# A change to a kernel

A Trainium2 kernel in raw Bass. Each change is traced through the code before it is run; then its result is given, and at the end why.

## The inputs

From the reference program:

~~~python
kernel_name = 'mk_prb_d1_jaxref_r8_32df17'
~~~

The reference program's inputs, by name, type and shape:

~~~text
L0_attn_x: float32 [8, 1024, 128]
L0_attn_W_off: float32 [128, 64]
L0_attn_b_off: float32 [64]
L0_attn_W_attn: float32 [128, 32]
L0_attn_b_attn: float32 [32]
L0_attn_W_out: float32 [128, 128]
L0_attn_b_out: float32 [128]
L0_ffn_router_w: float32 [8, 128]
L0_ffn_expert_bias: float32 [8]
L0_ffn_w1: float32 [8, 256, 128]
L0_ffn_w3: float32 [8, 256, 128]
L0_ffn_w2: float32 [8, 128, 256]
L0_ffn_sw1: float32 [2, 256, 128]
L0_ffn_sw3: float32 [2, 256, 128]
L0_ffn_sw2: float32 [2, 128, 256]
~~~

## The kernel

This version passes the check below. Parts that the changes do not touch are left out, as marked.

~~~python
from contextlib import ExitStack
import numpy as np
import concourse.bass as bass
from concourse import mybir
ALU = mybir.AluOpType
ACT = mybir.ActivationFunctionType
AX = mybir.AxisListType
F32 = mybir.dt.float32
F16 = mybir.dt.float16
I32 = mybir.dt.int32
I16 = mybir.dt.int16
U32 = mybir.dt.uint32
P = 128
BATCH, SEQ = 8, 1024
TOK = BATCH * SEQ
NT = TOK // P
BLK = 512
TPB = BLK // P
NB = TOK // BLK
HEADS, POINTS = 8, 4
HP = HEADS * POINTS
E, NSH, HID = 8, 2, 256
NE = E + NSH
NPAIR = E * (E - 1) // 2
PROJ = 2 * HP + E
RING = 4
ROUTED = -(-((TOK + NPAIR * (P - 1)) // P) // RING) * RING
SLOTS = ROUTED * P
ROWW = 132
CWA, CWB, TOKW = 128, 129, 130
XS = 4096.0
WS = 64.0
EPS = 1e-5
LO16, HI16 = 16, 8
GRP = 8
NG = HP // GRP
W1, W3, W2 = 0, HID, 2 * HID
WCOL = 3 * HID
def constants():
# ... lines 40 to 61 left out
        "token": token.astype(np.int32),
        "pad_row": pad,
        "ones32": np.ones((P, P), f32),
    }
def past(t, k):
    return not isinstance(t, int) or t >= k
def pipeline(eng, total, unroll, peel, parts):
    last = max(lag for lag, _ in parts)
    for s in range(unroll * peel):
        for lag, part in parts:
            if s >= lag:
                part((s - lag) // unroll, (s - lag) % unroll)
    with eng.Fori(peel, total // unroll) as g:
        for r in range(unroll):
            for lag, part in parts:
                part(g + (r - lag) // unroll, (r - lag) % unroll)
    for s in range(total, total + last):
        for lag, part in parts:
            if s - lag < total:
                part((s - lag) // unroll, (s - lag) % unroll)
def layer_kernel(nc, x, wall, wproj, bproj, w_out, b_out, const, out, sorted_rows, y_rows):
    with ExitStack() as ctx:
        def sb(name, shape, dt):
            return ctx.enter_context(nc.sbuf_tensor(name, shape, dt))
        def sem(name):
            return ctx.enter_context(nc.semaphore(name))
        pA = ctx.enter_context(nc.psum_tensor("pA", [P, 2, 512], F32))
        pB = ctx.enter_context(nc.psum_tensor("pB", [P, 2, 512], F32))
        pY = ctx.enter_context(nc.psum_tensor("pY", [P, 2, 512], F32))
        pV = ctx.enter_context(nc.psum_tensor("pV", [P, 2, 512], F32))
        base = sb("base", [P, NT, P], F32)
        rows = sb("rows", [P, NT, ROWW], I32)
        xT = sb("xT", [P, NB, 2, BLK], F16)
        whi = sb("whi", [P, NE, WCOL], F16)
        wlo = sb("wlo", [P, NE, WCOL], F16)
        wraw = sb("wraw", [P, 2, WCOL], F32)
        proj = sb("proj", [P, NT, PROJ], F32)
        wp_raw = sb("wp_raw", [P, PROJ], F32)
        wp = sb("wp", [P, 2, PROJ], F16)
        bp = sb("bp", [P, PROJ], F32)
        wo = sb("wo", [P, P], F32)
# ... lines 103 to 106 left out
        silu, hf = units[:, 0:2, :], units[:, 2:4, :]
        xs = units[:, 0:2, :].rearrange("p r (j c) -> p r j c", j=TPB)
        h_hi = sb("h_hi", [P, 4, 512], F16)
        h_lo = sb("h_lo", [P, 4, 512], F16)
# ... lines 111 to 117 left out
        rt = sb("rt", [P, 12, NT], F32)
# ... lines 119 to 127 left out
        seg16 = sb("seg16", [P, NPAIR], F16)
        segi = sb("segi", [P, 2, NPAIR], I32)
        slot = sb("slot", [P, NT], I32)
        tab16 = sb("tab16", [P, 2], F16)
        tab_scr = sb("tab_scr", [P, 2, NPAIR], F32)
        tab_f = sb("tab_f", [P, 2], F32)
        experts = sb("experts", [1, 2, P], I32)
        weight = sb("weight", [P, NT * HP], F32)
        wmax = free_hi[:, NT * HP:].rearrange("p (k g) -> p k g", k=2)
        fl16 = [a[:].rearrange("p u c -> p (u c)") for a in (h_hi, h_lo)]
        idx = free_lo[:, NT * HP:].bitcast(I16)
        ilo = sb("ilo", [P, NT * HP], I16)
        ihi = sb("ihi", [P, NT * HP], I16)
        table = sb("table", [P, BATCH, 2, HI16 * GRP], F16)
        proj_row = proj[:].rearrange("p t c -> p (t c)")
        hot = proj_row[:, 0:2048].bitcast(F16).rearrange("p (g b h) -> p g b h", b=LO16, h=GRP)
        aw = proj_row[:, 2048:4096].rearrange("p (g a h) -> p g a h", a=HI16, h=GRP)
        attn = sb("attn", [P, 8], F32)
        xr = (wraw[:].rearrange("p r c -> p (r c)")[:, 0:RING * ROWW].bitcast(I32)
              .rearrange("p (r w) -> p r w", r=RING))
        meta = sb("meta", [P, RING, 4], I32)
        xrT = xT[:, 0].rearrange("p s (r c) -> p (s r) c", c=2 * P)
        ya = xT[:, 1].rearrange("p s c -> p (s c)").bitcast(F32)[:, 0:2 * P].rearrange("p (r c) -> p r c", c=P)
        yt = sb("yt", [P, RING, P], F32)
        vscr = yt[:].rearrange("p (t r) c -> p t (r c)", t=2)
        tsel = yt[:].rearrange("p r c -> p (r c)").bitcast(F16).rearrange("p (g c) -> p g c", g=BATCH * 2)
        yidx = sb("yidx", [P, RING], I32)
        y_all = rows[:, :, 0:P].bitcast(F32)
        rows16 = rows[:].bitcast(F16)
        rows32 = rows[:].bitcast(F32)
        xr16 = xr.bitcast(F16)
        meta32 = meta[:].bitcast(F32)
        pA16, pV16 = pA[:].bitcast(F16), pV[:].bitcast(F16)
        x_in = [sem("x_in0"), sem("x_in1")]
        w_in = [sem("w_in0"), sem("w_in1")]
        const_in = sem("const_in")
        pad_out = sem("pad_out")
        w_split_hi = sem("w_split_hi")
        w_split = sem("w_split")
        wp_hi = sem("wp_hi")
        small_split = sem("small_split")
        pool_go = sem("pool_go")
# ... lines 170 to 215 left out
        d_meta = sem("d_meta")
        d_xt = sem("d_xt")
        d_l1 = sem("d_l1")
        d_silu = sem("d_silu")
        d_hf = sem("d_hf")
        d_hi = sem("d_hi")
        d_lo = sem("d_lo")
        d_l2 = sem("d_l2")
        d_ya = sem("d_ya")
        d_y = sem("d_y")
        d_out = [sem(f"d_out{r}") for r in range(RING)]
        y_in = [sem(f"y_in{r}") for r in range(4)]
        fin = sem("fin")
        out_done = sem("out_done")
        n_const = len(const) + 4
# ... lines 231 to 237 left out
        def _(sp):
            for dst, src in [(wp_raw[:], wproj), (bp[:], bproj), (wo[:], w_out), (bo_raw[:], b_out)] + [
                    (c[k] if k == "pair_ids" else c[k][:], const[k]) for k in const]:
                sp.dma_start(dst, src).then_inc(const_in, 16)
            for r in range(2):
                sp.dma_start(wraw[:, r, :], wall[r]).then_inc(w_in[r], 16)
            for r in range(2):
                sp.dma_start(base_blk[:, r, :], x_blk[r]).then_inc(x_in[r], 16)
            with sp.Fori(1, NB // 2) as b:
                for r in range(2):
                    sp.wait_ge(x_in[r], 16 * b)
                    sp.dma_start(base_blk[:, bass.ds(2 * b + r, 1), :],
                                 x_blk[bass.ds(2 * b + r, 1)].rearrange("o p w -> p o w")).then_inc(x_in[r], 16)
            sp.wait_ge(const_in, 16 * n_const)
            sp.dma_start(sorted_rows.rearrange("(t p) w -> p t w", p=P),
                         c["pad_row"][:].unsqueeze(1).broadcast_to([P, ROUTED, ROWW])).then_inc(pad_out, 16)
            with sp.Fori(1, NE // 2) as g:
                for r in range(2):
                    sp.wait_ge(w_split, 2 * g + r - 1)
                    sp.dma_start(wraw[:, r, :], wall[bass.ds(2 * g + r, 1)].rearrange("o p w -> p (o w)")
                                 ).then_inc(w_in[r], 16)
            sp.wait_ge(sorted_in, 16 * NT)
            for r in range(RING):
                sp.dma_start(xr[:, r, :], sorted_tiles[r]).then_inc(d_in[r], 16)
            with sp.Fori(1, ROUTED // RING) as g:
                for r in range(RING):
                    sp.wait_ge(d_turn, RING * g + (r + 1 - RING))
                    sp.wait_ge(d_meta, RING * g + (r + 1 - RING))
                    sp.dma_start(xr[:, r, :], sorted_tiles[bass.ds(RING * g + r, 1)].rearrange("o p w -> p (o w)")
                                 ).then_inc(d_in[r], 16)
            for r in range(RING):
                sp.wait_ge(d_out[r], 16 * (ROUTED // RING))
            for r in range(4):
                sp.dma_start(y_all[:, TPB * r:TPB * r + TPB, :], y_blk[r]).then_inc(y_in[r], 16)
            with sp.Fori(1, NB // 4) as q:
                for r in range(4):
                    sp.wait_ge(y_in[r], 16 * q)
                    sp.dma_start(y_all[:, bass.ds(16 * q + 4 * r, TPB), :],
                                 y_blk[bass.ds(4 * q + r, 1)].rearrange("o p j c -> p (o j) c")).then_inc(y_in[r], 16)
        @block.tensor
        def _(pe):
            pe.wait_ge(const_in, 16 * n_const)
            pe.matmul(pY[:, 1, 0:P], c["ones32"][:], wo[:], start=True, stop=True).then_inc(csum_done, 1)
            def turn(g, r):
                i = 2 * g + r
                pe.wait_ge(rows_lo, i + 1)
                if past(i, 2):
                    pe.wait_ge(xt_ready, i - 1)
                for bank, off in ((pA, 0), (pB, P)):
                    for j in range(TPB):
                        mm = pe.matmul(bank[:, r, j * P:(j + 1) * P],
                                       rows16[:, bass.ds(TPB * i + j, 1), off:off + P].rearrange("p o c -> p (o c)"),
                                       c["ident"][:], start=True, stop=True)
                mm.then_inc(turned, 1)
            def project(g, r):
                i = 2 * g + r
                pe.wait_ge(xt_ready, i + 1)
                if past(i, 2):
                    pe.wait_ge(proj_read, i - 1)
                for j in range(TPB):
                    for m, (s, w) in enumerate(((0, 0), (0, 1), (1, 0), (1, 1))):
                        mm = pe.matmul(pV[:, r, j * PROJ:(j + 1) * PROJ],
                                       xT[:, bass.ds(i, 1), s, j * P:(j + 1) * P].rearrange("p o c -> p (o c)"),
                                       wp[:, w, :], start=(m == 0), stop=(m == 3))
                mm.then_inc(proj_done, 1)
# ... lines 303 to 317 left out
            def first_products(b, u):
                n, x, h = 8 * b + u, (u // 2) % 2, u % 2
                if past(n, 2):
                    pe.wait_ge(hf_done, n - 1)
                xi = lambda s: xT[:, bass.ds(2 * b + u // 4, 1), s, :].rearrange("p o c -> p (o c)")
                for bank, col in ((pA, W1), (pB, W3)):
                    w = slice(col + h * P, col + (h + 1) * P)
                    pe.matmul(bank[:, u % 2, :], whi[:, x, w], xi(0), start=True, stop=False)
                    pe.matmul(bank[:, u % 2, :], whi[:, x, w], xi(1), start=False, stop=False)
                    mm = pe.matmul(bank[:, u % 2, :], wlo[:, x, w], xi(0), start=False, stop=True)
                mm.then_inc(l1, 1)
            def second_products(b, u):
# ... lines 330 to 334 left out
                for j in range(TPB):
# ... lines 336 to 339 left out
                    for m, (hid, wt) in enumerate(((h_hi, whi), (h_hi, wlo), (h_lo, whi))):
                        mm = pe.matmul(o, hid[:, u % 4, t], wt[:, x, w], start=False,
                                       stop=(u % 4 == 3 and m == 2), skip_group_check=True)
                mm.then_inc(l2, 1)
            def attention(b, u):
                r = u // 2
                if u % 2 == 0:
# ... lines 347 to 350 left out
                    for k in range(8):
                        mm = pe.transpose(pV16[:, 0, k * P:(k + 1) * P],
                                          hot[:, 8 * r + k, :, :].rearrange("p b h -> p (b h)"), c["ident"][:])
                    mm.then_inc(hot_turned, 1)
                else:
                    pe.wait_ge(hotT_ready, 4 * b + r + 1)
                    if past(8 * b + u, 2):
                        pe.wait_ge(v_read, 4 * b + r)
                    for k in range(8):
                        for s in range(2):
                            mm = pe.matmul(pV[:, 1, k * 64:(k + 1) * 64], hotT[:, r % 2, k * P:(k + 1) * P],
                                           table[:, bass.ds(b, 1), s, :].rearrange("p o c -> p (o c)"),
                                           start=(s == 0), stop=(s == 1))
                    mm.then_inc(v_done, 1)
            pe.wait_ge(w_split, NE)
            pe.wait_ge(small_split, 2)
            pe.wait_ge(experts_ready, 1)
            pe.wait_ge(table_ready, 1)
            pipeline(pe, 4 * NB, 8, 1, [(0, first_products), (0, attention), (2, second_products)])
            pe.wait_ge(y_read, NB)
            pe.wait_ge(v_read, 4 * BATCH)
            def expert(k, t):
                return pe.value_load(experts[0:1, k, bass.ds(t, 1)], min_val=NSH, max_val=NE - 1)
            def r_turn(g, r):
                t = RING * g + r
                pe.wait_ge(d_in[r], 16 * (g + 1))
                if past(t, 2):
                    pe.wait_ge(d_xt, t - 1)
                for s in range(2):
                    mm = pe.transpose(pV16[:, r % 2, s * P:(s + 1) * P], xr16[:, r, s * P:(s + 1) * P], c["ident"][:])
                mm.then_inc(d_turn, 1)
            def r_first(g, r):
                t = RING * g + r
                pair = [expert(k, t) for k in range(2)]
                pe.wait_ge(d_xt, t + 1)
                if past(t, 2):
                    pe.wait_ge(d_hf, t - 1)
                for k, e in enumerate(pair):
                    for bank, col in ((pA, W1), (pB, W3)):
                        for h in range(2):
                            o = bank[:, r % 2, (2 * k + h) * P:(2 * k + h + 1) * P]
                            w = slice(col + h * P, col + (h + 1) * P)
                            hi = whi[:, bass.ds(e, 1), w].rearrange("p o c -> p (o c)")
                            lo = wlo[:, bass.ds(e, 1), w].rearrange("p o c -> p (o c)")
                            pe.matmul(o, hi, xrT[:, r, 0:P], start=True, stop=False)
                            pe.matmul(o, hi, xrT[:, r, P:2 * P], start=False, stop=False)
                            mm = pe.matmul(o, lo, xrT[:, r, 0:P], start=False, stop=True)
                mm.then_inc(d_l1, 1)
            def r_second(g, r):
                t = RING * g + r
                pair = [expert(k, t) for k in range(2)]
                pe.wait_ge(d_lo, t + 1)
                if past(t, 2):
                    pe.wait_ge(d_y, t - 1)
                for k, e in enumerate(pair):
                    for h in range(2):
                        w = slice(W2 + h * P, W2 + (h + 1) * P)
                        for m, (hid, wt) in enumerate(((h_hi, whi), (h_hi, wlo), (h_lo, whi))):
                            mm = pe.matmul(pY[:, r % 2, k * P:(k + 1) * P],
                                           hid[:, r, (2 * k + h) * P:(2 * k + h + 1) * P],
                                           wt[:, bass.ds(e, 1), w].rearrange("p o c -> p (o c)"),
                                           start=(h == 0 and m == 0), stop=(h == 1 and m == 2))
                mm.then_inc(d_l2, 1)
            pipeline(pe, ROUTED, RING, 2, [(0, r_turn), (1, r_first), (3, r_second)])
        @block.scalar
        def _(act):
            act.wait_ge(const_in, 16 * n_const)
            nc.scalar.activation(wp[:, 0, :], wp_raw[:], ACT.Copy, scale=WS).then_inc(wp_hi, 1)
            act.wait_ge(bo_zero, 1)
            def split_high(g, r):
                act.wait_ge(w_in[r], 16 * (g + 1))
                nc.scalar.activation(whi[:, bass.ds(2 * g + r, 1), :].rearrange("p o c -> p (o c)"),
                                     wraw[:, r, :], ACT.Copy, scale=WS).then_inc(w_split_hi, 1)
            nc.scalar.activation(bo[0:1, 0, :], bo_raw[:], ACT.Copy, scale=WS).then_inc(wp_hi, 1)
            for r in range(NSH):
                split_high(0, r)
            act.wait_ge(var_ready, 1)
            nc.scalar.activation(st[:, 5, :], st[:, 4, :], ACT.Sqrt).then_inc(root_ready, 1)
            def rows_high(g, r):
                i = 2 * g + r
                act.wait_ge(xs_ready, i + 1)
                nc.scalar.copy(rows16[:, bass.ds(TPB * i, TPB), 0:P], xs[:, r, :, :]).then_inc(rows_hi, 1)
            def turned_copy(g, r):
                i = 2 * g + r
                act.wait_ge(turned, i + 1)
                for s, bank in enumerate((pA, pB)):
                    a = nc.scalar.copy(xT[:, bass.ds(i, 1), s, :].rearrange("p o c -> p (o c)"), bank[:, r, :])
                a.then_inc(xt_ready, 1)
            pipeline(act, NB, 2, 2, [(0, rows_high), (1, turned_copy)])
            act.wait_ge(gap_ready, 1)
            nc.scalar.activation(rt[:, 5, :], rt[:, 4, :], ACT.Exp).then_inc(gap_exp, 1)
            act.wait_ge(logit_ready, 1)
            nc.scalar.activation(weight[:], weight[:], ACT.Exp).then_inc(logit_exp, 1)
# ... lines 444 to 447 left out
            def silu_unit(b, u):
                n = 8 * b + u
                act.wait_ge(l1, n + 1)
                if past(n, 2):
                    act.wait_ge(hf_done, n - 1)
                nc.scalar.activation(silu[:, u % 2, :], pA[:, u % 2, :], ACT.Silu,
                                     scale=1 / (XS * WS)).then_inc(silu_done, 1)
            def hi_unit(b, u):
                n = 8 * b + u
                act.wait_ge(hf_done, n + 1)
                if past(n, 4):
                    act.wait_ge(l2, n - 3)
                nc.scalar.copy(h_hi[:, u % 4, :], hf[:, u % 2, :]).then_inc(hi_done, 1)
            def hot_copy(b, u):
                if u % 2 == 0:
                    r = u // 2
                    act.wait_ge(hot_turned, 4 * b + r + 1)
                    if past(8 * b + u, 3):
                        act.wait_ge(v_done, 4 * b + r - 1)
                    nc.scalar.copy(hotT[:, r % 2, :], pV16[:, 0, :]).then_inc(hotT_ready, 1)
            pipeline(act, 4 * NB, 8, 1, [(0, silu_unit), (0, hot_copy), (1, hi_unit)])
            act.wait_ge(hf_done, 4 * NB)
            act.wait_ge(l2, 4 * NB)
            def r_xt(g, r):
                t = RING * g + r
                act.wait_ge(d_turn, t + 1)
                if past(t, RING):
                    act.wait_ge(d_l1, t - RING + 1)
                nc.scalar.copy(xrT[:, r, :], pV16[:, r % 2, 0:2 * P]).then_inc(d_xt, 1)
            def r_silu(g, r):
                t = RING * g + r
                act.wait_ge(d_l1, t + 1)
                if past(t, 2):
                    act.wait_ge(d_hf, t - 1)
                nc.scalar.activation(silu[:, r % 2, :], pA[:, r % 2, :], ACT.Silu,
                                     scale=1 / (XS * WS)).then_inc(d_silu, 1)
            def r_hi(g, r):
                t = RING * g + r
                act.wait_ge(d_hf, t + 1)
                if past(t, RING):
                    act.wait_ge(d_l2, t - RING + 1)
                nc.scalar.copy(h_hi[:, r, :], hf[:, r % 2, :]).then_inc(d_hi, 1)
            def r_ya(g, r):
                t = RING * g + r
                act.wait_ge(d_l2, t + 1)
                act.wait_ge(d_meta, t + 1)
                if past(t, 2):
                    act.wait_ge(d_y, t - 1)
                nc.scalar.activation(ya[:, r % 2, :], pY[:, r % 2, 0:P], ACT.Copy,
                                     scale=meta32[:, r, 0:1]).then_inc(d_ya, 1)
            pipeline(act, ROUTED, RING, 2, [(0, r_xt), (1, r_silu), (2, r_hi), (4, r_ya)])
            with act.Fori(0, NB) as i:
                act.wait_ge(fin, i + 1)
                act.dma_start(out_blk[bass.ds(i, 1)].rearrange("o p w -> p (o w)"),
                              base_blk[:, bass.ds(i, 1), :].rearrange("p o w -> p (o w)")).then_inc(out_done, 16)
            act.wait_ge(out_done, 16 * NB)
        @block.gpsimd
        def _(pool):
            nc.gpsimd.memset(bo[:], 0.0).then_inc(bo_zero, 1)
            nc.gpsimd.memset(rows[:, :, 2 * P // 2:ROWW], 0).then_inc(meta_init, 1)
            pool.wait_ge(const_in, 16 * n_const)
            pool.wait_ge(meta_init, 1)
            nc.gpsimd.tensor_copy(rows[:, :, TOKW:TOKW + 1], c["token"][:].unsqueeze(2)).then_inc(meta_init, 1)
            def rows_low(g, r):
                i = 2 * g + r
                pool.wait_ge(rows_hi, i + 1)
                pool.sem_inc(pool_go, 1)
                nc.gpsimd.tensor_tensor(rows16[:, bass.ds(TPB * i, TPB), P:2 * P], xs[:, r, :, :],
                                        rows16[:, bass.ds(TPB * i, TPB), 0:P], ALU.subtract).then_inc(rows_lo, 1)
            pipeline(pool, NB, 2, 2, [(0, rows_low)])
            pool.wait_ge(slot_ready, 1)
            pool.wait_ge(cw_ready, 1)
            pool.wait_ge(pad_out, 16)
            for n in range(4 * NB):
                pool.indirect_dma_start(sorted_rows, bass.IndirectOffsetOnAxis(ap=slot[:, n:n + 1].bitcast(U32), axis=0),
                                        rows[:, n, :], None, bounds_check=SLOTS - 1).then_inc(sorted_in, 16)
                pool.wait_ge(hi_done, n + 1)
                nc.gpsimd.tensor_tensor(h_lo[:, n % 4, :], hf[:, n % 2, :], h_hi[:, n % 4, :],
                                        ALU.subtract).then_inc(lo_done, 1)
            def r_scatter(g, r):
                pool.wait_ge(d_y, RING * g + r + 1)
                pool.sem_inc(pool_go, 1)
                pool.indirect_dma_start(y_rows, bass.IndirectOffsetOnAxis(ap=yidx[:, r:r + 1].bitcast(U32), axis=0),
                                        yt[:, r, :], None, bounds_check=TOK - 1, oob_is_err=False).then_inc(d_out[r], 16)
            pipeline(pool, ROUTED, RING, 2, [(0, r_scatter)])
        @block.vector
        def _(dve):
            v = nc.vector
            steps = [0]
            def then(ins):
                steps[0] += 1
                ins.then_inc(dv, 1)
                dve.wait_ge(dv, steps[0])
            dve.wait_ge(csum_done, 1)
            then(v.tensor_scalar(csum[:], pY[:, 1, 0:P], 1 / XS, None, ALU.mult))
            dve.wait_ge(wp_hi, 1)
            v.scalar_tensor_tensor(wp[:, 1, :], wp_raw[:], WS, wp[:, 0, :], ALU.mult, ALU.subtract).then_inc(small_split, 1)
            dve.wait_ge(wp_hi, 2)
            v.scalar_tensor_tensor(bo[0:1, 1, :], bo_raw[:], WS, bo[0:1, 0, :], ALU.mult, ALU.subtract).then_inc(small_split, 1)
            def split_low(g, r):
                row = lambda a: a[:, bass.ds(2 * g + r, 1), :].rearrange("p o c -> p (o c)")
                dve.wait_ge(w_split_hi, 2 * g + r + 1)
                v.scalar_tensor_tensor(row(wlo), wraw[:, r, :], WS, row(whi), ALU.mult, ALU.subtract).then_inc(w_split, 1)
            for r in range(NSH):
                split_low(0, r)
            with dve.Fori(0, NB // 2) as g:
                for r in range(2):
                    dve.wait_ge(x_in[r], 16 * (g + 1))
                    for j in range(TPB):
                        t = TPB * (2 * g + r) + j
                        ins = v.bn_stats(stats[:, bass.ds(t, 1), :].rearrange("p o c -> p (o c)"),
                                         base[:, bass.ds(t, 1), :].rearrange("p o c -> p (o c)"))
                    ins.then_inc(stats_done, 1)
            dve.wait_ge(stats_done, NB)
            half = lambda k: stats[:, :, k]
# ... lines 563 to 566 left out
            then(v.tensor_tensor(st[:, 2, :], st[:, 2, :], st[:, 3, :], ALU.add))
            v.tensor_scalar(st[:, 4, :], st[:, 2, :], 1.0 / P, EPS, ALU.mult, ALU.add).then_inc(var_ready, 1)
            then(v.tensor_scalar(st[:, 0, :], st[:, 0, :], 0.5, None, ALU.mult))
            dve.wait_ge(root_ready, 1)
# ... lines 571 to 575 left out
            def normalise(g, r):
                i = 2 * g + r
                if past(i, 2):
                    dve.wait_ge(rows_lo, i - 1)
                for j in range(TPB):
                    t = TPB * i + j
                    ins = v.tensor_scalar(xs[:, r, j, :], base[:, bass.ds(t, 1), :].rearrange("p o c -> p (o c)"),
                                          st[:, 0, bass.ds(t, 1)], st[:, 7, bass.ds(t, 1)], ALU.subtract, ALU.mult)
                ins.then_inc(xs_ready, 1)
            def read_projections(g, r):
                i = 2 * g + r
                dve.wait_ge(proj_done, i + 1)
                v.scalar_tensor_tensor(proj[:, bass.ds(TPB * i, TPB), :],
                                       pV[:, r, 0:TPB * PROJ].rearrange("p (j c) -> p j c", c=PROJ), 1 / (XS * WS),
                                       bp[:].unsqueeze(1).broadcast_to([P, TPB, PROJ]),
                                       ALU.mult, ALU.add).then_inc(proj_read, 1)
            pipeline(dve, NB, 2, 2, [(0, normalise), (2, read_projections)])
            dve.wait_ge(proj_read, NB)
            logits = proj[:, :, 2 * HP:PROJ]
            wide8 = lambda a: a.unsqueeze(2).broadcast_to([P, NT, E])
            from_last = c["from_last"][:].unsqueeze(1).broadcast_to([P, NT, E])
            def largest(values, eq, score, out_max, out_rank):
                then(v.tensor_reduce(out_max, values, AX.X, ALU.max))
                then(v.tensor_tensor(eq, values, wide8(out_max), ALU.is_equal))
                then(v.tensor_tensor(score, eq, from_last, ALU.mult))
                then(v.tensor_reduce(out_rank, score, AX.X, ALU.max))
# ... lines 602 to 604 left out
            largest(r8[:, 3], r8[:, 0], r8[:, 1], rt[:, 2, :], rt[:, 3, :])
            v.tensor_tensor(rt[:, 4, :], rt[:, 2, :], rt[:, 0, :], ALU.subtract).then_inc(gap_ready, 1)
            then(v.tensor_tensor(rt[:, 6, :], rt[:, 1, :], rt[:, 3, :], ALU.max))
            then(v.tensor_tensor(rt[:, 7, :], rt[:, 1, :], rt[:, 3, :], ALU.min))
# ... lines 609 to 618 left out
            then(v.memset(seg[:, 0, :], 0.0))
            then(v.tensor_copy(seg[:, 0, 1:NPAIR], scan3[:, 0:NPAIR - 1, NT - 1]))
            v.tensor_tensor(seg16[:], scan3[:, :, NT - 1], seg[:, 0, :], ALU.subtract).then_inc(seg_ready, 1)
            dve.wait_ge(gap_exp, 1)
            then(v.tensor_scalar(rt[:, 6, :], rt[:, 5, :], 1.0, None, ALU.add))
            then(v.reciprocal(rt[:, 7, :], rt[:, 6, :]))
            then(v.tensor_scalar(rt[:, 7, :], rt[:, 7, :], 1 / WS, None, ALU.mult))
            then(v.tensor_tensor(rt[:, 8, :], rt[:, 7, :], rt[:, 5, :], ALU.mult))
            then(v.tensor_tensor(rt[:, 9, :], rt[:, 7, :], rt[:, 8, :], ALU.subtract))
            then(v.tensor_tensor(rt[:, 10, :], rt[:, 1, :], rt[:, 3, :], ALU.is_gt))
            then(v.tensor_tensor(rt[:, 9, :], rt[:, 9, :], rt[:, 10, :], ALU.mult))
            dve.wait_ge(meta_init, 2)
            then(v.tensor_tensor(rows32[:, :, CWA], rt[:, 8, :], rt[:, 9, :], ALU.add))
            v.tensor_tensor(rows32[:, :, CWB], rt[:, 7, :], rt[:, 9, :], ALU.subtract).then_inc(cw_ready, 1)
            dve.wait_ge(seg_done, 1)
            then(v.tensor_scalar(segi[:, 0, :], pY[:, 0, 32:32 + NPAIR], P - 1.0, None, ALU.add))
# ... lines 635 to 642 left out
            then(v.tensor_reduce(rt[:, 11, :], place3.rearrange("p q t -> p t q"), AX.X, ALU.add))
            v.tensor_copy(slot[:], rt[:, 11, :]).then_inc(slot_ready, 1)
            then(v.tensor_scalar(tab_scr[:, 0, :], seg[:, 3, :], c["part"][:], None, ALU.is_le))
            for k, name in enumerate(("pair_step_a", "pair_step_b")):
# ... lines 647 to 650 left out
            weight4 = weight[:].rearrange("p (t h k) -> p t h k", h=HEADS, k=POINTS)
            weight3 = weight[:].rearrange("p (g k) -> p g k", k=POINTS)
            then(v.tensor_reduce(wmax[:, 0, :].rearrange("p (t h) -> p t h", h=HEADS), att, AX.X, ALU.max))
            v.tensor_tensor(weight4, att, wmax[:, 0, :].rearrange("p (t h) -> p t h", h=HEADS).unsqueeze(3)
                            .broadcast_to([P, NT, HEADS, POINTS]), ALU.subtract).then_inc(logit_ready, 1)
            dve.wait_ge(tab_done, 1)
            v.tensor_scalar(experts[:], pY[0:1, 0, P:3 * P].rearrange("p (k t) -> p k t", k=2), float(NSH), None,
                            ALU.add).then_inc(experts_ready, 1)
            clipped, size = scratch_a, scratch_b
            whole = free_lo[:, 0:NT * HP].bitcast(I32)
            then(v.tensor_scalar(clipped.rearrange("p (t k) -> p t k", k=HP), proj[:, :, 0:HP], 127.5, -128.0,
                                 ALU.min, ALU.max))
            then(v.scalar_tensor_tensor(size, clipped, -1.0, clipped, ALU.mult, ALU.max))
# ... lines 664 to 686 left out
            for k in range(2):
                ins = v.tensor_tensor(table[:, 4 * k:4 * k + 4].rearrange("p b s c -> p (b s) c"),
                                      pV[:, k, :].rearrange("p (g c) -> p g c", g=8), same, ALU.mult)
            ins.then_inc(table_ready, 1)
            def one_hots(b, u):
                if u:
# ... lines 693 to 696 left out
                for k in range(LO16):
                    ins = v.tensor_scalar(hot[:, :, k, :], seg32(ilo), float(k), None, ALU.is_equal)
                ins.then_inc(hot_ready, 1)
                for k in range(HI16):
                    ins = v.scalar_tensor_tensor(aw[:, :, k, :], seg32(ihi), float(k), seg32(weight),
                                                 ALU.is_equal, ALU.mult)
                ins.then_inc(aw_ready, 1)
            def hf_unit(b, u):
                n = 8 * b + u
                dve.wait_ge(silu_done, n + 1)
                if past(n, 2):
                    dve.wait_ge(lo_done, n - 1)
                v.scalar_tensor_tensor(hf[:, u % 2, :], pB[:, u % 2, :], 1 / (XS * WS), silu[:, u % 2, :],
                                       ALU.mult, ALU.mult).then_inc(hf_done, 1)
            def weigh(b, u):
# ... lines 712 to 719 left out
                for t in range(2):
                    k = 2 * r + t
                    ins = v.tensor_tensor_reduce(vscr[:, t, :], pV[:, 1, t * 256:(t + 1) * 256],
                                                 aw[:, NG * k:NG * (k + 1), :, :].rearrange("p g a h -> p (g a h)"),
                                                 1.0, 0.0, ALU.mult, ALU.add, attn[:, k:k + 1])
                ins.then_inc(v_read, 1)
            def add_shared(b, u):
                if u % 4 != 3:
                    return
                i = 2 * b + u // 4
                dve.wait_ge(l2, 4 * i + 4)
                if u == 7:
                    dve.wait_ge(attn_added, b + 1)
                row = base_blk[:, bass.ds(i, 1), :].rearrange("p o w -> p (o w)")
                v.scalar_tensor_tensor(row, pY[:, u // 4, :], 1 / WS, row, ALU.mult, ALU.add).then_inc(y_read, 1)
            def add_attention(b, u):
                if u != 7:
                    return
                dve.wait_ge(v_read, 4 * b + 4)
                dve.wait_ge(y_read, 2 * b + 1)
                for k in range(8):
                    row = base[:, bass.ds(8 * b + k, 1), :].rearrange("p o c -> p (o c)")
                    ins = v.scalar_tensor_tensor(row, csum[:], attn[:, k:k + 1], row, ALU.mult, ALU.add)
                ins.then_inc(attn_added, 1)
            pipeline(dve, 4 * NB, 8, 1, [(0, one_hots), (0, hf_unit), (0, weigh), (2, add_shared), (0, add_attention)])
            dve.wait_ge(lo_done, 4 * NB)
            def r_meta(g, r):
                dve.wait_ge(d_in[r], 16 * (g + 1))
                if past(RING * g + r, RING):
                    dve.wait_ge(d_y, RING * g + r - RING + 1)
                v.tensor_copy(meta[:, r, :], xr[:, r, CWA:CWA + 4]).then_inc(d_meta, 1)
            def r_hf(g, r):
                t = RING * g + r
                dve.wait_ge(d_silu, t + 1)
                if past(t, 2):
                    dve.wait_ge(d_lo, t - 1)
                v.scalar_tensor_tensor(hf[:, r % 2, :], pB[:, r % 2, :], 1 / (XS * WS), silu[:, r % 2, :],
                                       ALU.mult, ALU.mult).then_inc(d_hf, 1)
            def r_lo(g, r):
                dve.wait_ge(d_hi, RING * g + r + 1)
                v.tensor_tensor(h_lo[:, r, :], hf[:, r % 2, :], h_hi[:, r, :], ALU.subtract).then_inc(d_lo, 1)
            def r_y(g, r):
                t = RING * g + r
                dve.wait_ge(d_ya, t + 1)
                if past(t, RING):
                    dve.wait_ge(d_out[r], 16 * g)
                v.scalar_tensor_tensor(yt[:, r, :], pY[:, r % 2, P:2 * P], meta32[:, r, 1:2], ya[:, r % 2, :],
                                       ALU.mult, ALU.add)
                v.tensor_copy(yidx[:, r:r + 1], meta[:, r, 2:3]).then_inc(d_y, 1)
            pipeline(dve, ROUTED, RING, 2, [(1, r_hf), (2, r_lo), (4, r_y), (0, r_meta)])
            dve.wait_ge(attn_added, BATCH)
            dve.wait_ge(y_read, NB)
            with dve.Fori(0, NB // 4) as q:
                for r in range(4):
                    dve.wait_ge(y_in[r], 16 * (q + 1))
                    tiles = base[:, bass.ds(4 * (4 * q + r), TPB), :]
                    v.tensor_tensor(tiles, tiles, y_all[:, bass.ds(4 * (4 * q + r), TPB), :], ALU.add).then_inc(fin, 1)
def kernel(**inputs):
    import concourse.bacc as _bacc
    from concourse.bass_utils import run_bass_kernel_spmd as _run
    a = {k.replace("L0_attn_", "").replace("L0_ffn_", "f_"): np.asarray(v) for k, v in inputs.items()}
    wproj = np.concatenate([a["W_off"][:, 0::2], a["W_attn"], a["f_router_w"].T], axis=1)
    bproj = np.concatenate([a["b_off"][0::2], a["b_attn"], a["f_expert_bias"]])
    w1 = np.concatenate([a["f_sw1"], a["f_w1"]])
    w3 = np.concatenate([a["f_sw3"], a["f_w3"]])
    w2 = np.concatenate([a["f_sw2"], a["f_w2"]])
    by_half = w2.transpose(0, 2, 1).reshape(NE, HID // P, P, P).transpose(0, 2, 1, 3).reshape(NE, P, HID)
    wall = np.concatenate([w1.transpose(0, 2, 1), w3.transpose(0, 2, 1), by_half], axis=2)
    const = constants()
    arrays = {
        "x": a["x"], "wall": wall, "wproj": wproj, "bproj": np.broadcast_to(bproj[None, :], (P, PROJ)),
        "w_out": a["W_out"], "b_out": a["b_out"][None, :],
    }
    arrays = {k: np.ascontiguousarray(v) for k, v in arrays.items()}
    arrays |= {"c_" + k: np.ascontiguousarray(v) for k, v in const.items()}
    nc = _bacc.Bacc("TRN2", target_bir_lowering=False, num_devices=1)
    dram = {k: nc.dram_tensor("in_" + k, v.shape, mybir.dt.from_np(v.dtype), kind="ExternalInput").ap()
            for k, v in arrays.items()}
    out = nc.dram_tensor("out_dram", a["x"].shape, F32, kind="ExternalOutput").ap()
    sorted_rows = nc.dram_tensor("sorted_rows", [SLOTS, ROWW], I32, kind="Internal").ap()
    y_rows = nc.dram_tensor("y_rows", [TOK, P], F32, kind="Internal").ap()
    consts = {k: dram["c_" + k] for k in const}
    layer_kernel(nc, dram["x"], dram["wall"], dram["wproj"], dram["bproj"], dram["w_out"], dram["b_out"],
                 consts, out, sorted_rows, y_rows)
    got = _run(nc, [{"in_" + k: v for k, v in arrays.items()}], core_ids=[0])
    return got.results[0]["out_dram"]
~~~

## The check

Each version is built for the chip and then run in the instruction-level simulator with its race detector on. The run must end, and the outputs must be finite and agree with the reference within bounds. A version can fail by a data race, a semaphore race, a deadlock, NaN or inf, wrong values, a read of memory that it has not written, or a refusal by the build. The simulator fills memory that was never written with NaN and refuses most reads of bytes that still belong to an earlier tile. The race detector takes semaphore waits and drains, with what follows from them, as order. Queue order serves between TensorE's matmuls and transposes, except in the row-tile case below; on another engine it does not order a compute instruction's write after an earlier compute instruction's read, whatever the distance. It also counts as data races, when nothing orders them, two engines on one PSUM bank and 32-partition quadrant, reads included; two matmuls from different row tiles of one tiling mode into one bank and quadrant; and two Pool instructions in which different Q7 cores both read or both write the same 16 partitions, the cores being counted from each operand's start partition. A wait on an engine's compute instruction covers its earlier compute instructions. Most reads of SBUF or PSUM bytes last written under another tensor's name are refused, padding included.

## Change 1, to the kernel above

~~~diff
--- before.py
+++ after.py
@@ -65,17 +65,22 @@
     }
 def past(t, k):
     return not isinstance(t, int) or t >= k
-def pipeline(eng, total, unroll, peel, parts):
+def pipeline(eng, total, unroll, peel, parts, begin=lambda g: None):
     last = max(lag for lag, _ in parts)
     for s in range(unroll * peel):
+        if s % unroll == 0:
+            begin(s // unroll)
         for lag, part in parts:
             if s >= lag:
                 part((s - lag) // unroll, (s - lag) % unroll)
     with eng.Fori(peel, total // unroll) as g:
+        begin(g)
         for r in range(unroll):
             for lag, part in parts:
                 part(g + (r - lag) // unroll, (r - lag) % unroll)
     for s in range(total, total + last):
+        if s % unroll == 0:
+            begin(s // unroll)
         for lag, part in parts:
             if s - lag < total:
                 part((s - lag) // unroll, (s - lag) % unroll)
@@ -85,15 +90,15 @@
             return ctx.enter_context(nc.sbuf_tensor(name, shape, dt))
         def sem(name):
             return ctx.enter_context(nc.semaphore(name))
-        pA = ctx.enter_context(nc.psum_tensor("pA", [P, 2, 512], F32))
-        pB = ctx.enter_context(nc.psum_tensor("pB", [P, 2, 512], F32))
+        pAB = ctx.enter_context(nc.psum_tensor("pAB", [P, 4, 512], F32))
+        pA, pB = pAB[:, 0:2, :], pAB[:, 2:4, :]
         pY = ctx.enter_context(nc.psum_tensor("pY", [P, 2, 512], F32))
         pV = ctx.enter_context(nc.psum_tensor("pV", [P, 2, 512], F32))
         base = sb("base", [P, NT, P], F32)
         rows = sb("rows", [P, NT, ROWW], I32)
         xT = sb("xT", [P, NB, 2, BLK], F16)
-        whi = sb("whi", [P, NE, WCOL], F16)
-        wlo = sb("wlo", [P, NE, WCOL], F16)
+        wsp = sb("wsp", [P, 2, NE, WCOL], F16)
+        whi, wlo = wsp[:, 0], wsp[:, 1]
         wraw = sb("wraw", [P, 2, WCOL], F32)
         proj = sb("proj", [P, NT, PROJ], F32)
         wp_raw = sb("wp_raw", [P, PROJ], F32)
@@ -131,7 +136,7 @@
         tab16 = sb("tab16", [P, 2], F16)
         tab_scr = sb("tab_scr", [P, 2, NPAIR], F32)
         tab_f = sb("tab_f", [P, 2], F32)
-        experts = sb("experts", [1, 2, P], I32)
+        experts = sb("experts", [1, P, 2], I32)
         weight = sb("weight", [P, NT * HP], F32)
         wmax = free_hi[:, NT * HP:].rearrange("p (k g) -> p k g", k=2)
         fl16 = [a[:].rearrange("p u c -> p (u c)") for a in (h_hi, h_lo)]
@@ -147,7 +152,6 @@
               .rearrange("p (r w) -> p r w", r=RING))
         meta = sb("meta", [P, RING, 4], I32)
         xrT = xT[:, 0].rearrange("p s (r c) -> p (s r) c", c=2 * P)
-        ya = xT[:, 1].rearrange("p s c -> p (s c)").bitcast(F32)[:, 0:2 * P].rearrange("p (r c) -> p r c", c=P)
         yt = sb("yt", [P, RING, P], F32)
         vscr = yt[:].rearrange("p (t r) c -> p t (r c)", t=2)
         tsel = yt[:].rearrange("p r c -> p (r c)").bitcast(F16).rearrange("p (g c) -> p g c", g=BATCH * 2)
@@ -157,7 +161,9 @@
         rows32 = rows[:].bitcast(F32)
         xr16 = xr.bitcast(F16)
         meta32 = meta[:].bitcast(F32)
-        pA16, pV16 = pA[:].bitcast(F16), pV[:].bitcast(F16)
+        pY16, pV16 = pY[:].bitcast(F16), pV[:].bitcast(F16)
+        pT16 = pV16[:, 0, 0:2 * P]
+        pS = pV[:, 1, 0:2 * P]
         x_in = [sem("x_in0"), sem("x_in1")]
         w_in = [sem("w_in0"), sem("w_in1")]
         const_in = sem("const_in")
@@ -220,8 +226,10 @@
         d_hf = sem("d_hf")
         d_hi = sem("d_hi")
         d_lo = sem("d_lo")
+        d_hturn = sem("d_hturn")
+        d_hT_hi = sem("d_hT_hi")
+        d_hT_lo = sem("d_hT_lo")
         d_l2 = sem("d_l2")
-        d_ya = sem("d_ya")
         d_y = sem("d_y")
         d_out = [sem(f"d_out{r}") for r in range(RING)]
         y_in = [sem(f"y_in{r}") for r in range(4)]
@@ -369,49 +377,65 @@
             pipeline(pe, 4 * NB, 8, 1, [(0, first_products), (0, attention), (2, second_products)])
             pe.wait_ge(y_read, NB)
             pe.wait_ge(v_read, 4 * BATCH)
-            def expert(k, t):
-                return pe.value_load(experts[0:1, k, bass.ds(t, 1)], min_val=NSH, max_val=NE - 1)
+            pairs = []
+            def load_pairs(g):
+                n = 2 * RING if past(g, 1) else RING
+                _, values = nc.values_load_multi_w_load_instructions(
+                    experts[0:1, bass.ds(RING * g + RING - n, n), :].rearrange("p t k -> p (t k)"),
+                    engines=(mybir.EngineType.PE,), min_val=NSH, max_val=NE - 1,
+                    skip_runtime_bounds_check_because="the table's entries are NSH plus sums of steps between experts")
+                pairs[:] = [None] * (2 * RING - n) + [values[2 * i:2 * i + 2] for i in range(n)]
             def r_turn(g, r):
                 t = RING * g + r
                 pe.wait_ge(d_in[r], 16 * (g + 1))
-                if past(t, 2):
-                    pe.wait_ge(d_xt, t - 1)
+                if past(t, 1):
+                    pe.wait_ge(d_xt, t)
                 for s in range(2):
-                    mm = pe.transpose(pV16[:, r % 2, s * P:(s + 1) * P], xr16[:, r, s * P:(s + 1) * P], c["ident"][:])
+                    mm = pe.transpose(pT16[:, s * P:(s + 1) * P], xr16[:, r, s * P:(s + 1) * P], c["ident"][:])
                 mm.then_inc(d_turn, 1)
             def r_first(g, r):
                 t = RING * g + r
-                pair = [expert(k, t) for k in range(2)]
                 pe.wait_ge(d_xt, t + 1)
                 if past(t, 2):
                     pe.wait_ge(d_hf, t - 1)
-                for k, e in enumerate(pair):
-                    for bank, col in ((pA, W1), (pB, W3)):
-                        for h in range(2):
-                            o = bank[:, r % 2, (2 * k + h) * P:(2 * k + h + 1) * P]
-                            w = slice(col + h * P, col + (h + 1) * P)
-                            hi = whi[:, bass.ds(e, 1), w].rearrange("p o c -> p (o c)")
-                            lo = wlo[:, bass.ds(e, 1), w].rearrange("p o c -> p (o c)")
-                            pe.matmul(o, hi, xrT[:, r, 0:P], start=True, stop=False)
-                            pe.matmul(o, hi, xrT[:, r, P:2 * P], start=False, stop=False)
-                            mm = pe.matmul(o, lo, xrT[:, r, 0:P], start=False, stop=True)
+                for k, e in enumerate(pairs[RING - 1 if r == RING - 1 else RING + r]):
+                    o = pAB[:, 2 * (r % 2) + k, :]
+                    hi, lo = (wsp[:, s, bass.ds(e, 1), 0:2 * HID].rearrange("p o c -> p (o c)") for s in range(2))
+                    pe.matmul(o, xrT[:, r, 0:P], hi, start=True, stop=False)
+                    pe.matmul(o, xrT[:, r, P:2 * P], hi, start=False, stop=False)
+                    mm = pe.matmul(o, xrT[:, r, 0:P], lo, start=False, stop=True)
                 mm.then_inc(d_l1, 1)
+            def r_hturn(g, r):
+                t = RING * g + r
+                pe.wait_ge(d_hi, t + 1)
+                pe.wait_ge(d_lo, t + 1)
+                if past(t, 1):
+                    pe.wait_ge(d_hT_hi, t)
+                    pe.wait_ge(d_hT_lo, t)
+                for s, part in enumerate((h_hi, h_lo)):
+                    for k in range(4):
+                        mm = pe.transpose(pY16[:, s, k * P:(k + 1) * P],
+                                          part[:, r % 2, k * P:(k + 1) * P], c["ident"][:])
+                mm.then_inc(d_hturn, 1)
             def r_second(g, r):
                 t = RING * g + r
-                pair = [expert(k, t) for k in range(2)]
-                pe.wait_ge(d_lo, t + 1)
-                if past(t, 2):
-                    pe.wait_ge(d_y, t - 1)
-                for k, e in enumerate(pair):
+                pe.wait_ge(d_hT_hi, t + 1)
+                pe.wait_ge(d_hT_lo, t + 1)
+                if past(t, 1):
+                    pe.wait_ge(d_y, t)
+                for k, e in enumerate(pairs[r]):
                     for h in range(2):
                         w = slice(W2 + h * P, W2 + (h + 1) * P)
-                        for m, (hid, wt) in enumerate(((h_hi, whi), (h_hi, wlo), (h_lo, whi))):
-                            mm = pe.matmul(pY[:, r % 2, k * P:(k + 1) * P],
-                                           hid[:, r, (2 * k + h) * P:(2 * k + h + 1) * P],
-                                           wt[:, bass.ds(e, 1), w].rearrange("p o c -> p (o c)"),
-                                           start=(h == 0 and m == 0), stop=(h == 1 and m == 2))
+                        q = 2 * k + h
+                        both = wsp[:, :, bass.ds(e, 1), w].rearrange("p s o c -> p s (o c)")
+                        hi = wsp[:, 0, bass.ds(e, 1), w].rearrange("p o c -> p (o c)")
+                        pe.matmul(pS.rearrange("p (s c) -> p s c", s=2),
+                                  h_hi[:, 2 + r % 2, q * P:(q + 1) * P], both,
+                                  start=(q == 0), stop=False, skip_group_check=True)
+                        mm = pe.matmul(pS[:, 0:P], h_lo[:, 2 + r % 2, q * P:(q + 1) * P], hi,
+                                       start=False, stop=(q == 3), skip_group_check=True)
                 mm.then_inc(d_l2, 1)
-            pipeline(pe, ROUTED, RING, 2, [(0, r_turn), (1, r_first), (3, r_second)])
+            pipeline(pe, ROUTED, RING, 2, [(0, r_turn), (1, r_first), (4, r_second), (3, r_hturn)], begin=load_pairs)
         @block.scalar
         def _(act):
             act.wait_ge(const_in, 16 * n_const)
@@ -473,29 +497,28 @@
                 act.wait_ge(d_turn, t + 1)
                 if past(t, RING):
                     act.wait_ge(d_l1, t - RING + 1)
-                nc.scalar.copy(xrT[:, r, :], pV16[:, r % 2, 0:2 * P]).then_inc(d_xt, 1)
+                nc.scalar.copy(xrT[:, r, :], pT16).then_inc(d_xt, 1)
             def r_silu(g, r):
                 t = RING * g + r
                 act.wait_ge(d_l1, t + 1)
                 if past(t, 2):
                     act.wait_ge(d_hf, t - 1)
-                nc.scalar.activation(silu[:, r % 2, :], pA[:, r % 2, :], ACT.Silu,
+                nc.scalar.activation(silu[:, r % 2, :].rearrange("p (k c) -> p k c", k=2),
+                                     pAB[:, 2 * (r % 2):2 * (r % 2) + 2, 0:HID], ACT.Silu,
                                      scale=1 / (XS * WS)).then_inc(d_silu, 1)
             def r_hi(g, r):
                 t = RING * g + r
                 act.wait_ge(d_hf, t + 1)
-                if past(t, RING):
-                    act.wait_ge(d_l2, t - RING + 1)
-                nc.scalar.copy(h_hi[:, r, :], hf[:, r % 2, :]).then_inc(d_hi, 1)
-            def r_ya(g, r):
-                t = RING * g + r
-                act.wait_ge(d_l2, t + 1)
-                act.wait_ge(d_meta, t + 1)
                 if past(t, 2):
-                    act.wait_ge(d_y, t - 1)
-                nc.scalar.activation(ya[:, r % 2, :], pY[:, r % 2, 0:P], ACT.Copy,
-                                     scale=meta32[:, r, 0:1]).then_inc(d_ya, 1)
-            pipeline(act, ROUTED, RING, 2, [(0, r_xt), (1, r_silu), (2, r_hi), (4, r_ya)])
+                    act.wait_ge(d_hturn, t - 1)
+                nc.scalar.copy(h_hi[:, r % 2, :], hf[:, r % 2, :]).then_inc(d_hi, 1)
+            def r_hT_hi(g, r):
+                t = RING * g + r
+                act.wait_ge(d_hturn, t + 1)
+                if past(t, 2):
+                    act.wait_ge(d_l2, t - 1)
+                nc.scalar.copy(h_hi[:, 2 + r % 2, :], pY16[:, 0, 0:512]).then_inc(d_hT_hi, 1)
+            pipeline(act, ROUTED, RING, 2, [(0, r_xt), (3, r_hT_hi), (1, r_silu), (1, r_hi)])
             with act.Fori(0, NB) as i:
                 act.wait_ge(fin, i + 1)
                 act.dma_start(out_blk[bass.ds(i, 1)].rearrange("o p w -> p (o w)"),
@@ -524,12 +547,20 @@
                 pool.wait_ge(hi_done, n + 1)
                 nc.gpsimd.tensor_tensor(h_lo[:, n % 4, :], hf[:, n % 2, :], h_hi[:, n % 4, :],
                                         ALU.subtract).then_inc(lo_done, 1)
+            def r_lo(g, r):
+                t = RING * g + r
+                pool.wait_ge(d_hi, t + 1)
+                if past(t, 2):
+                    pool.wait_ge(d_hturn, t - 1)
+                pool.sem_inc(pool_go, 1)
+                nc.gpsimd.tensor_tensor(h_lo[:, r % 2, :], hf[:, r % 2, :], h_hi[:, r % 2, :],
+                                        ALU.subtract).then_inc(d_lo, 1)
             def r_scatter(g, r):
                 pool.wait_ge(d_y, RING * g + r + 1)
                 pool.sem_inc(pool_go, 1)
                 pool.indirect_dma_start(y_rows, bass.IndirectOffsetOnAxis(ap=yidx[:, r:r + 1].bitcast(U32), axis=0),
                                         yt[:, r, :], None, bounds_check=TOK - 1, oob_is_err=False).then_inc(d_out[r], 16)
-            pipeline(pool, ROUTED, RING, 2, [(0, r_scatter)])
+            pipeline(pool, ROUTED, RING, 2, [(1, r_lo), (4, r_scatter)])
         @block.vector
         def _(dve):
             v = nc.vector
@@ -622,7 +653,7 @@
             dve.wait_ge(gap_exp, 1)
             then(v.tensor_scalar(rt[:, 6, :], rt[:, 5, :], 1.0, None, ALU.add))
             then(v.reciprocal(rt[:, 7, :], rt[:, 6, :]))
-            then(v.tensor_scalar(rt[:, 7, :], rt[:, 7, :], 1 / WS, None, ALU.mult))
+            then(v.tensor_scalar(rt[:, 7, :], rt[:, 7, :], 1 / (XS * WS), None, ALU.mult))
             then(v.tensor_tensor(rt[:, 8, :], rt[:, 7, :], rt[:, 5, :], ALU.mult))
             then(v.tensor_tensor(rt[:, 9, :], rt[:, 7, :], rt[:, 8, :], ALU.subtract))
             then(v.tensor_tensor(rt[:, 10, :], rt[:, 1, :], rt[:, 3, :], ALU.is_gt))
@@ -654,7 +685,7 @@
             v.tensor_tensor(weight4, att, wmax[:, 0, :].rearrange("p (t h) -> p t h", h=HEADS).unsqueeze(3)
                             .broadcast_to([P, NT, HEADS, POINTS]), ALU.subtract).then_inc(logit_ready, 1)
             dve.wait_ge(tab_done, 1)
-            v.tensor_scalar(experts[:], pY[0:1, 0, P:3 * P].rearrange("p (k t) -> p k t", k=2), float(NSH), None,
+            v.tensor_scalar(experts[:].rearrange("p t k -> p k t"), pY[0:1, 0, P:3 * P].rearrange("p (k t) -> p k t", k=2), float(NSH), None,
                             ALU.add).then_inc(experts_ready, 1)
             clipped, size = scratch_a, scratch_b
             whole = free_lo[:, 0:NT * HP].bitcast(I32)
@@ -753,27 +784,33 @@
                 dve.wait_ge(d_silu, t + 1)
                 if past(t, 2):
                     dve.wait_ge(d_lo, t - 1)
-                v.scalar_tensor_tensor(hf[:, r % 2, :], pB[:, r % 2, :], 1 / (XS * WS), silu[:, r % 2, :],
-                                       ALU.mult, ALU.mult).then_inc(d_hf, 1)
-            def r_lo(g, r):
-                dve.wait_ge(d_hi, RING * g + r + 1)
-                v.tensor_tensor(h_lo[:, r, :], hf[:, r % 2, :], h_hi[:, r, :], ALU.subtract).then_inc(d_lo, 1)
+                for k in range(2):
+                    ins = v.scalar_tensor_tensor(hf[:, r % 2, k * HID:(k + 1) * HID],
+                                                 pAB[:, 2 * (r % 2) + k, HID:2 * HID], meta32[:, r, k:k + 1],
+                                                 silu[:, r % 2, k * HID:(k + 1) * HID], ALU.mult, ALU.mult)
+                ins.then_inc(d_hf, 1)
+            def r_hT_lo(g, r):
+                t = RING * g + r
+                dve.wait_ge(d_hturn, t + 1)
+                if past(t, 2):
+                    dve.wait_ge(d_l2, t - 1)
+                v.tensor_copy(h_lo[:, 2 + r % 2, :], pY16[:, 1, 0:512]).then_inc(d_hT_lo, 1)
             def r_y(g, r):
                 t = RING * g + r
-                dve.wait_ge(d_ya, t + 1)
+                dve.wait_ge(d_l2, t + 1)
                 if past(t, RING):
                     dve.wait_ge(d_out[r], 16 * g)
-                v.scalar_tensor_tensor(yt[:, r, :], pY[:, r % 2, P:2 * P], meta32[:, r, 1:2], ya[:, r % 2, :],
-                                       ALU.mult, ALU.add)
+                v.tensor_reduce(yt[:, r, :], pS.rearrange("p (s c) -> p c s", s=2), AX.X, ALU.add)
                 v.tensor_copy(yidx[:, r:r + 1], meta[:, r, 2:3]).then_inc(d_y, 1)
-            pipeline(dve, ROUTED, RING, 2, [(1, r_hf), (2, r_lo), (4, r_y), (0, r_meta)])
+            pipeline(dve, ROUTED, RING, 2, [(3, r_hT_lo), (1, r_hf), (4, r_y), (0, r_meta)])
             dve.wait_ge(attn_added, BATCH)
             dve.wait_ge(y_read, NB)
             with dve.Fori(0, NB // 4) as q:
                 for r in range(4):
                     dve.wait_ge(y_in[r], 16 * (q + 1))
                     tiles = base[:, bass.ds(4 * (4 * q + r), TPB), :]
-                    v.tensor_tensor(tiles, tiles, y_all[:, bass.ds(4 * (4 * q + r), TPB), :], ALU.add).then_inc(fin, 1)
+                    v.scalar_tensor_tensor(tiles, y_all[:, bass.ds(4 * (4 * q + r), TPB), :], 1 / WS, tiles,
+                                           ALU.mult, ALU.add).then_inc(fin, 1)
 def kernel(**inputs):
     import concourse.bacc as _bacc
     from concourse.bass_utils import run_bass_kernel_spmd as _run
~~~

### Trace

1. Hunks in order.
 - `pipeline` gains `begin(g)`, called at the start of each group of `unroll` steps.
 - `pA`/`pB` become views of `pAB` (4 banks), and `whi`/`wlo` views of `wsp`. `experts` becomes `[1, P, 2]` and `ya` goes.
 - `pY16`, `pT16` (pV bank 0) and `pS` (pV bank 1, 256 columns) are new. Semaphores `d_hturn`, `d_hT_hi` and `d_hT_lo` are added, `d_ya` removed.
 - PE: `load_pairs`, one-bank `r_turn`, token-major `r_first`, new `r_hturn`, new `r_second` into `pS`.
 - ACT: `r_xt` from `pT16`, `r_silu` over two banks, `r_hi` on slot r%2, new `r_hT_hi`; `r_ya` removed.
 - Pool: `r_lo` moves here. DVE: `rt[:, 7]` scale, `experts` write view, `r_hf` in two halves with `meta32` as scalar, `r_hT_lo`, `r_y` as a reduce, final add with 1/WS.

2. Pair indices. ROUTED: 8192 + 28*127 = 11748, 92 tiles, already a multiple of 4. At g=0, n=4 loads experts 0..3 into `pairs[4..7]`. At g=5, n=8 loads tiles 16..23. `r_second` at step 20+r handles tile 16+r and uses `pairs[r]`, correct. `r_first` at step 20 handles tile 19 with r=3 and uses `pairs[3]`, tile 19. At step 21 it handles tile 20 and uses `pairs[4]`, correct. The tail `begin(23)` loads tiles 88..95 of 128, in bounds, and every column was written by the `experts` instruction. PE waited on `experts_ready`. Up to sixteen values are loaded per group; the Trainium skill does not say how many registers there are.

3. Values. `r_first` uses lhsT `xrT` [feature, token] and moving columns 0:512, W1 then W3, giving [token, 512] in one bank, exactly 2 KiB. `r_silu` takes 0:256 of both expert banks; `r_hf` takes 256:512. The previous scales were 1/(XS*WS) on W3 and cw/WS at the end. Now cw carries 1/(XS*WS) and the final add multiplies by 1/WS. The products agree.

4. `r_hturn` transposes four 128-column blocks of `h_hi` into pY bank 0 and four of `h_lo` into bank 1, each 512 fp16, even and aligned. `r_second` has q=0 `start=True` over all 256 columns of `pS`. This clears the bits of pV bank 1 and writes both halves. The later matmuls accumulate, `h_lo*hi` onto 0:P alone. No second group is open in that bank. The `r_y` reduce adds the halves: hi*hi + lo*hi + hi*lo. Correct.

5. Buffer reuse on PE and ACT. `r_turn(t)` waits `d_xt >= t`, so `r_xt(t-1)` has read bank 0. `r_first(t)` waits `d_hf >= t-1`, so the banks of parity t were read by `hf(t-2)` and, before it, by `silu(t-2)`. `r_hturn(t)` waits both hT counts at t, so both pY banks were read. `r_second(t)` waits `d_y >= t`; the increment sits on the copy after the reduce, and a wait covers earlier instructions. `pS` is closed.

6. h slots. `r_hi(t)` overwrites slot t%2, last read by `lo(t-2)` and `hturn(t-2)`. It waits `d_hturn >= t-1`, and `hturn(t-2)` waited for `d_lo`. `r_lo(t)` on Pool has the same wait. Slots 2+t%2 wait `d_l2 >= t-1`. `hf(t)` waits `d_lo >= t-1`, and lo followed hi. All closed. At entry, ACT's `l2` and `hf_done` waits at 4*NB precede `d_hi`, which guards the Pool write to slot 0.

7. Deadlock at step s. PE: turn(s), first(s-1), second(s-4), hturn(s-3). ACT: xt(s), hT_hi(s-3), silu(s-1), hi(s-1). DVE: hT_lo(s-3), hf(s-1), y(s-4), meta(s). `second(s-4)` needs hT of s-4, issued in step s-1, which needs `hturn(s-4)`, the last PE item of step s-1. `hturn(s-3)` needs hi and lo of s-3 from step s-2. `hf(s-1)` needs `silu(s-1)`, after `hT_hi(s-3)`, after `hturn(s-3)`; PE reaches that without DVE's step s. No cycle. The first step and the tail only omit items.

8. Waits that went with `r_ya`. It held `act.wait_ge(d_meta, t + 1)`, and DVE's `r_y` reached it through `d_ya`. That was one order from `r_meta`'s write to DVE's read of `meta32` in `r_y`. Now `d_meta` is waited on only by SP, before reloading `xr`. `r_y(t)` waits `d_l2`, which follows `d_hT_lo(t)`, a DVE instruction of step t+3 and later than `meta(t)`, so the `yidx` copy is covered.

9. Is `r_hf(t)` covered too? It reads `meta32[:, r, k:k + 1]`, written by `v.tensor_copy(meta[:, r, :], ...)` on the same engine. Its waits are `d_silu >= t+1` and `d_lo >= t-1`. For t=0, DVE issues `meta(0)` in step 0 and `hf(0)` next in step 1, with no DVE instruction between. `d_silu` 1 comes from `silu(0)`, after `d_l1` 1, after `d_xt` 1, after `d_turn` 1, after `d_in[0]` 16. That chain starts at the load, beside `meta(0)`, and never includes its completion.

10. Middle trip, t=20. `meta(20)` ends DVE step 20. `hf(20)` is in step 21, after `hT_lo(18)`. The newest DVE work that the chain can name comes through ACT's `hT_hi(18)`: `hturn(18)` needs `hT_lo(17)`, and PE's earlier `second(17)` needs `y(16)`. Both precede `meta(20)` in step 20. The Pool path gives `hi(18)`, older. SP's load of `xr(21)` needs only `meta(17)`. Nothing covers `meta(20)`.

11. Could queue order serve? The Trainium skill's VectorE page says the DRAIN does not make a same-engine read-after-write safe, and that a per-partition scalar read by the next op without a semaphore is stale. This is that shape at t=0: a pointer scalar written by the immediately preceding DVE instruction. In practice the `d_silu` wait is long, so the value would usually be there, but the detector goes by ordering and not by elapsed time.

12. Other operands. `r_hf` has one PSUM tensor, one SBUF tensor and a pointer scalar, legal. Pool's `r_lo` touches SBUF only. The 2-bank `r_silu` read on ACT is a read, not a matmul write. `wsp` is the same size as `whi` plus `wlo`. The left-out lines may name `whi` or `pA`; slices behave alike.

13. Weighing: values, slots, banks and lags hold together. The one open place is `meta` to `r_hf` on DVE, unordered at every tile and adjacent at tile 0, since `r_hf` now reads `meta32` without a wait for `d_meta`. The forecast is a data race on `meta`. The remaining doubt is whether the detector accepts this order on one queue.

Verdict before the run: it fails with a data race (chance of passing: 17 in 100).

### Result

The version failed with a data race.

~~~text
RaceCondition: Single-core race (core 0)
READ(meta) without proper synchronization with prior op WRITE(meta) which is DVE instruction #703, but this READ is only synchronized with DVE instructions through #702.
Prior Instruction I-4390 : DVE TensorCopy wait:S[d_in0]>=16 out=[dt.int32@meta_set:[[16, 128], [1, 4]]] in=[dt.int32@wraw_set+128:[[1536, 128], [1, 4]]]  update:S[d_meta]++1
Current Instruction I-4392 : DVE TensorScalarPtr wait:S[d_silu]>=1 out=[dt.float32@units_set+1024:[[2048, 128], [1, 256]]] in=[dt.float32@pAB_set+256:[[2048, 128], [1, 256]], dt.float32@meta_set:[[16, 128], [1, 1]], dt.float32@units_set:[[2048, 128], [1, 256]]] op0=AluOpType.mult reverse0=False op1=AluOpType.mult reverse1=False apply_transpose=False is_tensor_scalar_addr=False is_scalar_tensor_tensor=True is_tensor_tensor_scan=False negate_second_output=False 
~~~

## Trying a fix

Step 9 found it: at tile 0 the write of `meta` is I-4390, DVE #703, and the read is I-4392 in `r_hf`, whose `S[d_silu]>=1` leaves it synchronized only through #702. The repair owes `r_hf(t)` a wait for `d_meta` at `t + 1`.

~~~diff
--- before.py
+++ after.py
@@ -782,4 +782,5 @@
             def r_hf(g, r):
                 t = RING * g + r
+                dve.wait_ge(d_meta, t + 1)
                 dve.wait_ge(d_silu, t + 1)
                 if past(t, 2):
~~~

`r_meta(t)` is issued in DVE step t and `r_hf(t)` in step t+1 before `r_meta(t + 1)`, so the count `t + 1` is reachable and exact, and no deadlock arises. Both halves of `r_hf` and the later `yidx` copy in `r_y` are then ordered after the write. Overwrites of `meta` already wait for `d_y`. The remaining risk is a second fault past tile 0, in the new buffers, the pair loads or the values, none of which shows on recounting. Chance of passing: 85 in 100.

The patched version passed the check.

The run confirms that the wait in `r_hf` closes the race and that no second fault stops the check; the patched version was not run on a chip. The patch cures the fault: the read now follows the copy's completion. It takes back nothing of the change and costs one wait per tile. `act.wait_ge(d_meta, t + 1)` in `r_silu` would also do, since `d_silu` would carry that order to `r_hf`.

## Why change 1 failed

The deciding rule is the detector's: on DVE, issue order alone does not order a read after an earlier write. The Trainium skill's VectorE page agrees, with stale pointer scalars measured in the next DVE op. Before the change `r_hf` read no meta, and `r_ya` and `d_ya` ordered the readers.

Chip harm is unclear. Tiles 0 and 1 have the copy directly before `r_hf`, but the time that the `d_silu` wait takes may let it finish.

The trace in hindsight. The forecast was right, and step 9 decided it. Step 2 is wrong that the tile count is already a multiple of 4: the code's floor division `// P` gives 91, and the rounding to `RING` makes it 92, so the indices traced there still hold. Step 10's bounds hold on recounting: `hT_lo(17)` and `y(16)` both precede `meta(20)`, and the load of `xr(21)` needs `d_meta` 18. The doubt left in step 13, whether the detector accepts queue order, is settled by the message. The register doubt in step 2 is settled for the build, since both versions got past it. Step 12 leaned on left-out lines for uses of `whi` and `pA`, and that remark does not carry the verdict. The patched version passed, which bears out the trace's finding that values, slots, banks and lags hold together.

To carry over. When a change moves the use of a small per-tile operand to an earlier stage, or deletes the stage that waited for it, check that the new reader is ordered after the producer's completion, by its own wait, through another wait or by a drain, even when both run on the Vector engine.
